# A change to a kernel

A Trainium2 kernel in raw Bass. Each change is traced through the code before it is run; then its result is given, and at the end why.

## The inputs

From the reference program:

~~~python
kernel_name = 'mk_adj_resnorm_d4_adj_64_3a7f29'
~~~

The reference program's inputs, by name, type and shape:

~~~text
x: float32 [3327, 64]
adj: float32 [3327, 3327]
L0_gnn_W: float32 [2, 128, 64]
L1_gnn_t: float32 [1]
L2_gnn_weight: float32 [64, 64]
L2_gnn_bias: float32 [64]
L3_gnn_W: float32 [64, 64]
L3_gnn_Theta: float32 [64, 64]
L3_gnn_Wq: float32 [64, 64]
L3_gnn_bq: float32 [64]
L3_gnn_Wv: float32 [64, 64]
L3_gnn_bv: float32 [64]
~~~

## The kernel

This version passes the check below. Parts that the changes do not touch are left out, as marked.

~~~python
from contextlib import ExitStack
import concourse.bass as bass
import numpy as np
from concourse import mybir
F32 = mybir.dt.float32
BF16 = mybir.dt.bfloat16
I16 = mybir.dt.int16
I8 = mybir.dt.int8
F8 = mybir.dt.float8e4
ALU = mybir.AluOpType
ACT = mybir.ActivationFunctionType
X = mybir.AxisListType.X
# ... lines 13 to 15 left out
D = 64
P = 128
NB = (N + P - 1) // P
NP = NB * P
HALF = NP // 2
# ... lines 21 to 23 left out
BANK = 512
# ... lines 25 to 43 left out
DECAY_SHIFT = 27
MARK = 1 << 14
THETA0, THETA_MAX, LAM = 0.000244, 0.0003, 0.1
EARLY_WEIGHTS = ["w0_agg", "w0_self", "w1_agg", "w1_self", "decay_w"]
LATE_WEIGHTS = ["hyper_w", "theta", "value_w", "query_w"]
# ... lines 49 to 76 left out
def part_of_row(name, k):
    row = NB - 1 - k if name.startswith("decay") else EARLY_ORDER[name][k]
# ... lines 79 to 89 left out
CHUNKS = [slice(0, 4), slice(4, 8), slice(8, HB)]
PARTS = [slice(2 * c.start, 2 * c.stop) for c in CHUNKS]
CHUNK_COLS = [slice(c.start * P, c.stop * P) for c in CHUNKS]
EDGE_ORDER = [h * HB + b for c in CHUNKS for h in range(2) for b in range(HB)[c]]
EARLY_ORDER = {"hop0": EDGE_ORDER, "hop1": EDGE_ORDER[::-1], "ode": EDGE_ORDER}
PART_ORDER = {"hop0": (2, 1, 0), "hop1": (0, 1, 2), "ode": (2, 1, 0)}
EARLY_AT = {0: 7, 1: 6, 2: 4}
EARLY_LNS = 6
# ... lines 98 to 100 left out
ROW_ORDER = {"edge": EDGE_ORDER, "att": list(range(NB)), "cos": OTHER_ROWS + KEPT_ROWS, "down": KEPT_ROWS + OTHER_ROWS,
# ... lines 102 to 106 left out
OWN = HALF - SHARE
SHARED = NB - 2
PRUNES = NB + NB - KEPT_BLOCKS
def late_places():
# ... lines 111 to 113 left out
    for name, _ in PASSES:
# ... lines 115 to 117 left out
        for k, row in enumerate(ROW_ORDER[kind]):
            if kind == "down" and row in resident:
                slot, free = resident[row], None
            else:
# ... lines 122 to 124 left out
                slot = min(homes, key=lambda s: last[s])
                free = last[slot] + 1
                count[slot] += 1
            last[slot] = BASE[name] + k
            places[name, k] = slot, count[slot], free
            if kind == "cos" and row in KEPT_ROWS:
                resident[row] = slot
    return places
LATE_PLACES = late_places()
def piece_place(name, k, c):
# ... lines 135 to 140 stand in the diff
def build_program(nc, adj, adj_t, x_nodes, early_weights, late_weights, rows, bq, consts, decay_consts, x_kept, out):
    ctx = ExitStack()
    with ctx:
        def sb(name, cols, dt):
            return ctx.enter_context(nc.sbuf_tensor(name, [P, cols], dt))
        def sem(name):
            return ctx.enter_context(nc.semaphore(name))
        slots = [sb(f"slot{i}", NP, F32) for i in range(RING)]
        arena = sb("arena", NB * NP // 4, F32)
# ... lines 150 to 152 left out
        shared = sb("shared", 3 * NP + HALF, F32)
# ... lines 154 to 158 left out
        cur = sb("cur", NB * D, F32)
# ... lines 160 to 168 left out
        scr_a = work(NB * D)
        scr_b = work(NB * D)
# ... lines 171 to 188 left out
        early_wt = hats[:, 0:len(EARLY_WEIGHTS) * P]
        W = {n: t[:, i * P:(i + 1) * P] for names, t in ((EARLY_WEIGHTS, early_wt), (LATE_WEIGHTS, wt))
             for i, n in enumerate(names)}
        rowt = sb("rowt", D + 2, F32)
        value_bias, query_bias, decay_bias = rowt[:, 0:D], rowt[:, D:D + 1], rowt[:, D + 1:D + 2]
        cst = sb("cst", 2 * P + 2 * NB, F32)
        ident, twice = cst[:, 0:P], cst[:, P:2 * P]
        real, not_real = cst[:, 2 * P:2 * P + NB], cst[:, 2 * P + NB:2 * P + 2 * NB]
        ident_b = sb("ident_b", P, BF16)
        comp_b = sb("comp_b", NB, BF16)
        zeros_b = sb("zeros_b", P, BF16)
        ones_b = sb("ones_b", BANK, BF16)
        ones32 = sb("ones32", 32, F32)
# ... lines 202 to 208 stand in the diff
        row_rz = sb("row_rz", 3, F32)
        gates = sb("gates", 2, F32)
        negmax = sb("negmax", 3, F32)
        rowsum = sb("rowsum", 3, F32)
        cut = sb("cut", 2, F32)
        eps_t = sb("eps_t", 1, F32)
        ps = ctx.enter_context(nc.psum_tensor("ps", [P, 8 * BANK], F32))
        def bank(b, cols=BANK, at=0):
            return ps[:, b * BANK + at:b * BANK + at + cols]
        def node_psum(first):
            return blocks3(ps[:, first * BANK:first * BANK + NB * D])
# ... lines 220 to 229 left out
        def halves(t):
            return t.rearrange("p (h n) -> p h n", h=2)
# ... lines 232 to 235 left out
        def of_part(t, c):
            return blocks3(t)[:, PARTS[c]]
# ... lines 238 to 242 left out
        def part_small(t, c):
            return t[:, PARTS[c]]
        def part_spread(t, c):
            return per_node(t)[:, PARTS[c]]
# ... lines 247 to 252 left out
        const_loaded = sem("const_loaded")
# ... lines 254 to 256 left out
        consts_cast = sem("consts_cast")
# ... lines 258 to 281 left out
        part_squared = sem("part_squared")
# ... lines 283 to 314 left out
        reduction_ready = sem("reduction_ready")
# ... lines 316 to 320 left out
        part_sum = sem("part_sum")
        all_sum = sem("all_sum")
# ... lines 323 to 332 left out
        edeg_read = sem("edeg_read")
        turned_psum = sem("turned_psum")
# ... lines 335 to 341 stand in the diff
        up_last = sem("up_last")
        stored = sem("stored")
        block = ctx.enter_context(nc.Block())
        def place_of(name, k):
# ... lines 346 to 348 left out
            if BASE[name] < EARLY:
                order, loads = EARLY_PLACES[name]
                s = order[k % EARLY_RING]
# ... lines 352 to 357 stand in the diff
            return slot
        def slot_of(name, k):
            return place_of(name, k)[0]
        def products_of(name):
            return att_prod if name.startswith("att") else prod
        @block.sync
        def _(sp):
# ... lines 365 to 371 stand in the diff
                sp.dma_start(rowt[:, D:D + 2], bq).then_inc(late_loaded, 16)
                sp.dma_start(decay_rows, decay_consts).then_inc(late_loaded, 16)
            def early_stream(name):
                for k in range(EARLY_RING if name in RESIDENT else 0, NB):
                    row = EARLY_ORDER[name][k]
                    if name == "hop0" and k == 2:
# ... lines 378 to 384 stand in the diff
                    free = last_early_use(HALF_HOMES[n // 2]) if n < HALF_RING else BASE["decay0"] + n - HALF_RING
                    sp.wait_ge(block_done, EARLY_RING + free + 1)
                    dst, loaded, _ = place_of(f"decay{q}", k)
                    src = halves(adj_t[(NB - 1 - k) * P:(NB - k) * P, :])[:, :, q * QUART:(q + 1) * QUART]
                    sp.dma_start(halves(dst), src).then_inc(loaded, 16)
            def late_stream(name, source, first=0, last=NB):
                kind, it = name[:-1], int(name[-1])
                for k, row in enumerate(ROW_ORDER[kind]):
                    home, _, free = LATE_PLACES[name, k]
                    if free is None or not first <= k < last:
                        continue
                    sp.wait_ge(block_done, EARLY_RING + free)
                    behind = free - 1 - BASE[f"cos{it}"]
                    if kind in ("cos", "down") and 0 <= behind < SHARED:
                        sp.wait_ge(share_summed, it * SHARED + behind + 1)
                    if name == "edge1" and home > 5 and k < 8:
                        sp.wait_ge(turned_psum, NB)
                    if name == "edge0" and home == 5:
                        sp.wait_ge(decay_used, 4 + 2 * NB)
                    if kind == "down" and home == 4 and k < 6:
                        sp.wait_ge(piece_read, (2 * it + 2) * NB * 4 + 5)
                    if kind == "down" and home == 8 and k < 7:
                        sp.wait_ge(piece_read, (2 * it + 2) * NB * 4 + 5)
                        sp.wait_ge(pruned, it * PRUNES + NB - 1)
                        sp.wait_ge(product_free, (2 * it + 2) * NB + 1)
                    if kind == "down" and home == 5 and k < 7:
# ... lines 411 to 418 stand in the diff
            decay_stream(0, range(NB))
            ahead = 6
            for j in range(ahead):
                decay_stream(1, range(NB)[4 * j:4 * j + 4])
                late_stream("edge0", adj, first=j, last=j + 1)
            decay_stream(1, range(4 * ahead, NB))
            for it in range(2):
                late_stream(f"edge{it}", adj, first=0 if it else ahead)
                if it == 0:
                    sp.wait_ge(part_ready, 3)
                    sp.dma_start(x_kept, cur[:, :]).then_inc(kept, 16)
                    sp.wait_ge(kept, 16)
                    sp.sem_inc(kept_read, 1)
                late_stream(f"att{it}", adj)
                late_stream(f"cos{it}", adj)
                late_stream(f"down{it}", adj)
                if it == 1:
# ... lines 436 to 443 stand in the diff
        @block.gpsimd
        def _(pool):
            pool.memset(zeros_b[:, :], 0.0).then_inc(consts_made, 1)
            pool.memset(ones_b[:, :], 1.0).then_inc(consts_made, 1)
            pool.memset(ones32[:, :], 1.0).then_inc(consts_made, 1)
            pool.memset(start_bits, -float(MARK - NEIGHBOURS * P) / P).then_inc(consts_made, 1)
            pool.memset(eps_t[:, :], LN_EPS).then_inc(consts_made, 1)
            def add_tail(it, k):
                n = it * ADDED + k
                product = halves(att_prod[k % 3])[:, :, TAIL * P:HALF]
# ... lines 454 to 460 left out
                if k:
                    pool.tensor_tensor(tail_sums, tail_sums, tail_product, ALU.add).then_inc(tail_added, 1)
                else:
                    pool.sem_inc(tail_added, 1)
            def cut_of(it, k):
# ... lines 466 to 470 left out
                pool.tensor_scalar(cut[:, one], rowsum[:, one], thresholds(it)[1], small["blocked"][:, at:at + 1],
                                   ALU.mult, ALU.add).then_inc(row_cut, 1)
            def prune_share(it, k):
                product, slot = (halves(t)[:, :, OWN:HALF] for t in (prod[k % 2], slot_of(f"cos{it}", k)[:, :]))
# ... lines 475 to 481 left out
                pool.tensor_tensor(slot, slot, marks, ALU.mult).then_inc(share_pruned, 1)
            def node_softmax(r):
                pool.wait_ge(part_max, r + 1)
                pool.partition_all_reduce(tiny["gmax"][:, :], tiny["pmax"][:, :], P, RMAX).then_inc(all_max, 1)
                pool.wait_ge(part_sum, r + 1)
                pool.partition_all_reduce(tiny["gsum"][:, :], tiny["psum_"][:, :], P, RADD).then_inc(all_sum, 1)
            for it in range(2):
                if it == 0:
                    pool.wait_ge(kept_read, 1)
                for k in range(ADDED):
# ... lines 492 to 500 stand in the diff
        def _(pe):
            pe.sem_inc(block_done, EARLY_RING)
            pe.sem_inc(piece_read, 5)
            pe.sem_inc(product_free, 2)
            pe.sem_inc(decay_used, 4)
# ... lines 506 to 515 stand in the diff
                                      slot[:, h * HALF + o:h * HALF + o + w], start=k == 0)
                    if last_block and c != PART_ORDER[name][2]:
                        last.then_inc(agg_part, 1)
                last.then_inc(block_done, 1)
            def gather(name, k, source, slot):
                row = ROW_ORDER[name[:-1]][k]
# ... lines 522 to 527 stand in the diff
                last.then_inc(block_done, 1)
            def early_fold(n, c, right):
                pe.wait_ge(early_cols[c], n + 1)
                for i, b in enumerate(range(HB)[CHUNKS[c]]):
                    o = early_psum(c)[:, i * P:(i + 1) * P]
                    last = mm(o, agg_f[:, b * P:(b + 1) * P], W[right + "_agg"], stop=False)
                    last = mm(o, xt[:, b * P:(b + 1) * P], W[right + "_self"], start=False)
                last.then_inc(folded, 1)
            def to_nodes(left, right, first):
                for b in range(HB):
                    last = mm(ps[:, first * BANK + b * P:first * BANK + (b + 1) * P], left[:, b * P:(b + 1) * P], right)
                return last
            def to_features(source, first):
# ... lines 541 to 556 left out
            def turn_part(it, c, x_now):
                pe.wait_ge(part_ready, 3 * it + c + 1)
                for b in range(HB)[CHUNKS[c]]:
                    last = pe.transpose(ps[:, 4 * BANK + b * P:4 * BANK + (b + 1) * P], x_now[:, b * P:(b + 1) * P], ident)
                last.then_inc(part_turned, 1)
            def value_part(it, c):
                pe.wait_ge(part_xt, 3 * it + c + 1)
                for b in range(HB)[CHUNKS[c]]:
                    last = mm(ps[:, 4 * BANK + b * P:4 * BANK + (b + 1) * P], xt[:, b * P:(b + 1) * P], W["value_w"])
                last.then_inc(part_value, 1)
            def keep_running(steps):
                for _ in range(steps):
                    mm(bank(0), zeros_b[:, :], ones_b[:, :])
            pe.wait_ge(consts_made, 5)
            for k in range(NB):
                if k == 0:
# ... lines 573 to 582 stand in the diff
            for k in range(NB):
                pe.wait_ge(x_ready, 3 - part_of_row("hop1", k))
                aggregate("hop1", k, cur)
                if k == 0:
                    early_fold(0, 0, "w0")
                elif k == 5:
                    pe.wait_ge(x_ready, 3)
                    to_features(cur[:, :], 4).then_inc(xt_psum, 1)
# ... lines 591 to 594 left out
            keep_running(12)
# ... lines 596 to 617 left out
            pe.wait_ge(consts_cast, 4)
# ... lines 619 to 674 left out
            def product(name, left, right):
# ... lines 676 to 679 left out
                def piece(k, c):
                    buf, ago = piece_place(name, k, c)
                    row = ROW_ORDER[name[:-1]][k]
# ... lines 683 to 724 left out
                if sums:
                    pe.wait_ge(tail_added, (it + 1) * ADDED)
                    for b in range(NB - 2 * TAIL):
# ... lines 728 to 733 stand in the diff
            def turn_sums(it, sums):
                pe.wait_ge(colsum_sbuf, 3 * it + (2 if sums else 3))
                for t in range(SUM_COLS // P):
                    last = pe.transpose(turned_sums[:, t * P:(t + 1) * P], col_rows[:, t * P:(t + 1) * P], ident)
                last.then_inc(colsum_t, 1)
            for it in range(2):
                if it == 1:
                    for c in range(3):
                        fold_part(c, W["theta"], agg_cols[c], 1 if c == 2 else 2)
                    turn_part(1, 0, cur)
                    turn_part(1, 1, cur)
                    value_part(1, 0)
                    turn_part(1, 2, cur)
                    value_part(1, 1)
                def between(k, it=it):
# ... lines 749 to 760 left out
                    if k == 9:
                        pe.wait_ge(value_ready, 3 * it + 3)
                        on_both_partition_halves(W["query_w"], xt, 0).then_inc(query_half, 1)
                    elif k == 11:
                        pe.wait_ge(query_f32, 4 * it + 2)
                        on_both_partition_halves(W["query_w"], xt, 1).then_inc(query_half, 1)
                    elif k == 13:
                        pe.wait_ge(query_f32, 4 * it + 4)
                        pe.wait_ge(hat_ready, it + 1)
                        to_features(scr_b, 4).then_inc(hat_psum, 1)
                    elif k in (15, 17):
                        n = (15, 17).index(k)
                        pe.wait_ge(hat_copied, 5 * it + 1 + 2 * n)
                        on_both_partition_halves(twice, hat_right, n).then_inc(hat_psum, 1)
                    elif k == 19:
                        pe.wait_ge(hat_copied, 5 * it + 5)
# ... lines 777 to 783 stand in the diff
                pe.wait_ge(proj_read, it + 1)
                product(f"att{it}", query, edge_right)
                turn_sums(it, True)
                keep_running(8)
                pe.wait_ge(comp_ready, 2 * it + 1)
                for b in range(HB):
                    for h in range(2):
                        marks = comp_b[:, 2 * b + h:2 * b + h + 1].to_broadcast([P, D])
                        last = mm(ps[h * D:(h + 1) * D, 2 * BANK + b * P:2 * BANK + (b + 1) * P], marks, ident_b[:, :])
# ... lines 793 to 823 left out
                def up_gather(k, it=it):
                    if k == NB - 1:
                        pe.wait_ge(up_last, it + 1)
                    else:
                        pe.wait_ge(up_pruned, it * NB + k + 1)
# ... lines 829 to 842 left out
        def _(act):
# ... lines 844 to 850 left out
            def features(r, first=0):
                act.wait_ge(xt_psum, r + 1)
                act.activation(xt[:, 0:2 * BANK], bank(first, 2 * BANK), ACT.Copy).then_inc(xt_act, 1)
            def root(dst, src, ready, n, done, bias=0.0):
                act.wait_ge(ready, n)
                act.activation(dst, src, ACT.Sqrt, bias=bias).then_inc(done, 1)
            def evac_part(c, source, n_done):
                act.wait_ge(block_done, EARLY_RING + n_done)
                act.activation(agg_f[:, CHUNK_COLS[c]], source[:, CHUNK_COLS[c]], ACT.Copy).then_inc(agg_cols[c], 1)
            def square_part(n, c):
                act.wait_ge(part_centred, n + 1)
                act.activation(of_part(scr_b, c), of_part(scr_a, c), ACT.Square).then_inc(part_squared, 1)
            def root_part(n, c):
                act.wait_ge(part_var, n + 1)
                act.activation(part_small(small["var"][:, :], c), part_small(small["mean"][:, :], c), ACT.Sqrt,
                               bias=eps_t[:, 0:1], scale=1.0 / D).then_inc(part_sd, 1)
            def xt_part(it, c):
                act.wait_ge(part_turned, 3 * it + c + 1)
                cols = CHUNK_COLS[c]
                act.activation(xt[:, cols], ps[:, 4 * BANK + cols.start:4 * BANK + cols.stop], ACT.Copy)\
                    .then_inc(part_xt, 1)
            def early_tanh(n, rank, c, dst, done):
                act.wait_ge(folded, 3 * n + rank + 1)
                act.activation(of_part(dst, c), blocks3(early_psum(c)), ACT.Tanh).then_inc(done, 1)
# ... lines 875 to 935 left out
            for it in range(2):
# ... lines 937 to 947 left out
                act.activation(hat_right, bank(4, HALF), ACT.Copy).then_inc(hat_copied, 1)
# ... lines 949 to 955 left out
                act.activation(edge_right[:, 0:2 * BANK], ps[:, 0:2 * BANK], ACT.Copy).then_inc(evac_act, 1)
                def exps(name, k):
                    bufs = products_of(name)
                    act.wait_ge(negmax_ready, PRODUCTS.index(name) * NB + k + 1)
# ... lines 960 to 964 left out
                def node_exp(r):
                    act.wait_ge(soft_bias, r + 1)
                    act.activation(small["node_e"][:, :], small["node_z"][:, :], ACT.Exp, bias=tiny["ngmax"][:, :],
                                   accum_out=tiny["psum_"][:, :]).then_inc(part_sum, 1)
                act.wait_ge(colsum_psum, 2 * it + 1)
                act.activation(col_rows[:, 0:BANK], bank(6), ACT.Copy).then_inc(colsum_sbuf, 1)
                node_exp(2 * it)
                def sign(k):
                    act.wait_ge(row_cut, it * NB + k + 1)
                    row = ROW_ORDER["cos"][k]
                    act.activation(interleaved(sign_marks[:, row * NP:(row + 1) * NP]), halves(prod[k % 2][:, 0:NP]),
                                   ACT.Sign, bias=cut[:, k % 2:k % 2 + 1], scale=-1.0, saturate=False)                        .then_inc(product_free, 1)
                act.wait_ge(right_ready, 2 * it + 2)
                def sum_share(k):
# ... lines 979 to 982 left out
                    act.activation(halves(share_sink[:, :]), halves(slot_of(f"cos{it}", k)[:, :])[:, :, OWN:HALF], ACT.Copy,
                                   accum_out=small["conn_share"][:, at:at + 1]).then_inc(share_summed, 1)
# ... lines 985 to 988 left out
                    sign(k)
                root(small["structural"][:, :], small["edeg"][:, :], deg_sq, it + 1, deg_rt)
# ... lines 991 to 996 stand in the diff
                        if pair == 1:
                            act.wait_ge(agg_psum, 4 * it + 4)
                        elif pair:
                            act.wait_ge(up_pruned, it * NB + 2 * (pair - 1))
                        act.activation(turned[pair % 2][:, cols],
                                       ps[:, 4 * BANK:4 * BANK + HALF].bitcast(I16)[:, cols], ACT.Copy)\
                            .then_inc(turned_sbuf, 1)
                copy_turned(0)
                act.wait_ge(block_done, EARLY_RING + BASE[f"up{it}"])
# ... lines 1006 to 1009 left out
                evac_part(0, ps, BASE[f"up{it}"] + NB)
                evac_part(2, ps, BASE[f"up{it}"] + NB)
                if it == 1:
                    def end_root(c):
                        act.wait_ge(end_var, c + 1)
                        act.activation(part_small(small["var"][:, :], c), part_small(small["conn"][:, :], c), ACT.Sqrt)\
                            .then_inc(part_sd, 1)
                    def blocks_of(c):
                        return range(PARTS[c].start, PARTS[c].stop)
                    act.wait_ge(end_mean, 1)
                    for b in blocks_of(0):
                        act.activation(scr_b[:, b * D:(b + 1) * D], scr_a[:, b * D:(b + 1) * D], ACT.Square,
                                       bias=small["imp"][:, b:b + 1], accum_out=small["conn"][:, b:b + 1])\
# ... lines 1023 to 1039 stand in the diff
            def link(ins):
                links[0] += 1
                ins.then_inc(dve_chain, 1)
                dve.wait_ge(dve_chain, links[0])
# ... lines 1044 to 1047 left out
            def features(r, first=0):
                dve.wait_ge(xt_psum, r + 1)
                dve.tensor_copy(xt[:, 2 * BANK:HALF], bank(first, HALF - 2 * BANK, 2 * BANK)).then_inc(xt_dve, 1)
            def centre_part(c):
                mean = small["mean"][:, :]
                link(dve.tensor_reduce(part_small(mean, c), of_part(scr_a, c), axis=X, op=ALU.add))
                dve.scalar_tensor_tensor(out=of_part(scr_a, c), in0=part_spread(mean, c), scalar=-1.0 / D,
                                         in1=of_part(scr_a, c), op0=ALU.mult, op1=ALU.add).then_inc(part_centred, 1)
            def var_part(n, c):
                dve.wait_ge(part_squared, n + 1)
# ... lines 1058 to 1068 left out
            def new_x_part(c):
                if c < 2:
                    scale_part(EARLY_LNS + c, c).then_inc(part_ready, 1)
# ... lines 1072 to 1075 left out
            def value_part(it, c):
                dve.wait_ge(part_value, 3 * it + c + 1)
                bias = per_feature(value_bias)[:, PARTS[c]]
                dve.tensor_tensor(of_part(scr_a, c), part_psum(c), bias, ALU.add).then_inc(value_ready, 1)
# ... lines 1080 to 1089 left out
            def drift_part(c):
# ... lines 1091 to 1094 left out
                link(dve.scalar_tensor_tensor(out=mean, in0=part_small(small["rnorm"][:, :], c), scalar=1.0 / D, in1=drift,
                                              op0=ALU.mult, op1=ALU.subtract))
                link(dve.tensor_tensor(mean, mean, drift, ALU.add))
                dve.tensor_tensor(of_part(scr_a, c), of_part(scr_a, c), part_spread(small["mean"][:, :], c),
                                  ALU.subtract).then_inc(part_centred, 1)
            def split_part(c):
                dve.wait_ge(support_psum, 3 - c)
                sup = support3.rearrange("p (b c d) -> p b c d", c=3, d=D)[:, PARTS[c]]
                part = of_part(scr_a, c)
                link(dve.tensor_copy(sup[:, :, 0], blocks3(early_psum(c))))
                link(dve.tensor_tensor(part, blocks3(early_psum(c)), sup[:, :, 0], ALU.subtract))
                link(dve.tensor_copy(sup[:, :, 1], part))
                dve.tensor_tensor(sup[:, :, 2], part, sup[:, :, 1], ALU.subtract).then_inc(support_ready, 1)
# ... lines 1108 to 1118 stand in the diff
            dve.tensor_copy(rest_tri, decay_rows[:, P:2 * P]).then_inc(consts_cast, 1)
            early_evac(1, "hop1")
            dve.wait_ge(x_loaded, 16)
# ... lines 1122 to 1143 left out
            def mask_of(k, q):
                slot = landed(dve, f"decay{q}", k)
                dve.wait_ge(decay_used, q * NB + k + 1)
                dve.tensor_scalar(nbr[(2 * q + k) % 4], slot, 0.0, None, ALU.not_equal).then_inc(block_done, 1)
# ... lines 1148 to 1186 left out
            dve.tensor_scalar(agg_f[:, QUART:HALF], bank(6, QUART), decay_bias, None, ALU.add).then_inc(agg_cols[1], 1)
# ... lines 1188 to 1249 left out
            def node_softmax(r, meanwhile=None):
                dve.tensor_reduce(tiny["pmax"][:, :], small["node_z"][:, :], axis=X, op=ALU.max).then_inc(part_max, 1)
                dve.wait_ge(all_max, r + 1)
                dve.tensor_scalar(tiny["ngmax"][:, :], tiny["gmax"][:, :], -1.0, None, ALU.mult).then_inc(soft_bias, 1)
# ... lines 1254 to 1259 left out
            for it in range(2):
                th_comp, th_edge, th_node = thresholds(it)
                S = {n: t[:, :] for n, t in small.items()}
                dve.tensor_scalar(tiny["query_shift"][:, :], query_bias, D ** -0.5, None, ALU.mult).then_inc(shift_ready, 1)
# ... lines 1264 to 1278 left out
                link(dve.tensor_reduce(S["imp"], blocks3(scr_b), axis=X, op=ALU.add))
                dve.tensor_scalar(S["imp"], S["imp"], 1e-16, None, ALU.max).then_inc(struct_sq, 1)
                dve.wait_ge(struct_done, it + 1)
                link(dve.scalar_tensor_tensor(out=S["imp"], in0=S["structural"], scalar=0.5, in1=real, op0=ALU.mult,
                                              op1=ALU.mult))
                link(dve.tensor_tensor(S["imp"], S["imp"], not_real, ALU.add))
                dve.wait_ge(block_done, EARLY_RING + BASE[f"att{it}"])
                dve.tensor_copy(edge_right[:, 2 * BANK:HALF], ps[:, 2 * BANK:HALF]).then_inc(evac_dve, 1)
# ... lines 1287 to 1296 left out
                dve.tensor_copy(col_rows[:, BANK:SUM_COLS], bank(7, SUM_COLS - BANK)).then_inc(colsum_sbuf, 1)
# ... lines 1298 to 1308 left out
                dve.tensor_scalar(S["blocked"], S["comp"], -HUGE, HUGE, ALU.mult, ALU.add).then_inc(comp_ready, 1)
# ... lines 1310 to 1316 left out
                dve.tensor_copy(hat_right[HI, HALF - 1:HALF], hat_right[HI, HALF - 2:HALF - 1]).then_inc(right_ready, 1)
# ... lines 1318 to 1326 left out
                def prune(k):
                    slot = slot_of(f"cos{it}", k)
                    row = ROW_ORDER["cos"][k]
                    conn = S["conn"][:, place(row):place(row) + 1]
                    if k < SHARED:
# ... lines 1332 to 1334 left out
                        dve.scalar_tensor_tensor(out=own, in0=marks, scalar=0.0, in1=own, op0=ALU.is_le, op1=ALU.mult,
                                                 accum_out=conn).then_inc(pruned, 1)
                    else:
                        dve.wait_ge(row_cut, it * NB + k + 1)
                        dve.scalar_tensor_tensor(out=slot[:, 0:N], in0=prod[k % 2][:, 0:N],
                                                 scalar=cut[:, k % 2:k % 2 + 1], in1=slot[:, 0:N], op0=ALU.is_ge,
                                                 op1=ALU.mult, accum_out=conn).then_inc(pruned, 1)
# ... lines 1342 to 1344 left out
                link(dve.tensor_tensor(S["conn"], S["conn"], S["conn_share"], ALU.add))
                dve.tensor_scalar(S["edeg"], S["conn"], 1e-6, None, ALU.max).then_inc(deg_sq, 1)
                link(dve.tensor_tensor(S["imp"], S["conn"], S["norm"], ALU.mult))
# ... lines 1348 to 1355 left out
                    link(dve.tensor_scalar(S["imp"], S["node_e"], 1.0 / th_node, None, ALU.mult))
                node_softmax(2 * it + 1, degrees)
                link(dve.scalar_tensor_tensor(out=S["imp"], in0=S["imp"], scalar=tiny["gsum"][:, 0:1], in1=S["colsum"],
                                              op0=ALU.is_ge, op1=ALU.mult))
                for b in (slice(NB - KEPT_BLOCKS, NB), slice(0, NB - KEPT_BLOCKS)):
                    dve.tensor_tensor(blocks3(cur[:, :])[:, b], blocks3(xw[:, :])[:, b], per_node(S["imp"])[:, b], ALU.mult)\
                        .then_inc(down_ready, 1)
                def down(k):
                    slot = halves(landed(dve, f"down{it}", k)[:, :])
                    row = ROW_ORDER["down"][k]
                    dve.scalar_tensor_tensor(out=slot, in0=interleaved(signs[:, row * NP:(row + 1) * NP]), scalar=0.0,
                                             in1=slot, op0=ALU.is_le, op1=ALU.mult).then_inc(pruned, 1)
                for k in range(KEPT_BLOCKS, NB):
                    down(k)
                    if k == KEPT_BLOCKS + 1:
                        on_column_sums(2 * it + 1, lambda sums, of: dve.tensor_scalar(
                            of(S["edeg"]), sums, 1e-6, None, ALU.max)).then_inc(edeg_read, 1)
# ... lines 1373 to 1384 stand in the diff
                        return
                    dve.scalar_tensor_tensor(out=slot, in0=marks,
                                             scalar=0.0, in1=slot, op0=ALU.is_le, op1=ALU.mult).then_inc(up_pruned, 1)
                def normalise(c):
                    dve.wait_ge(agg_psum, 4 * it + c + 1)
                    dve.tensor_tensor(blocks3(cur[:, :])[:, chunk_of(c)], node_psum(4)[:, chunk_of(c)],
                                      per_node(S["edeg"])[:, chunk_of(c)], ALU.mult).then_inc(up_ready, 1)
                up(0)
                normalise(0)
                up(1)
# ... lines 1395 to 1403 left out
                dve.wait_ge(block_done, EARLY_RING + BASE[f"up{it}"] + NB)
                dve.tensor_copy(agg_f[:, CHUNK_COLS[1]], ps[:, CHUNK_COLS[1]]).then_inc(agg_cols[1], 1)
                if it == 0:
                    for c in range(3):
                        relu_part(3 + c, c, cur[:, :]).then_inc(part_ready, 1)
            def kept_part(c):
                mean = part_small(small["mean"][:, :], c)
                dve.wait_ge(part_folded, 7 + c)
                link(dve.scalar_tensor_tensor(out=of_part(scr_a, c), in0=part_psum(c), scalar=0.0, in1=of_part(xw[:, :], c),
                                              op0=ALU.max, op1=ALU.add))
# ... lines 1414 to 1428 stand in the diff
            def inverse_of(c):
# ... lines 1430 to 1448 stand in the diff
    from concourse.bass_utils import run_bass_kernel_spmd
    def f(a):
# ... lines 1451 to 1491 left out
~~~

## The check

Each version is built for the chip and then run in the instruction-level simulator with its race detector on. The run must end, and the outputs must be finite and agree with the reference within bounds. A version can fail by a data race, a semaphore race, a deadlock, NaN or inf, wrong values, a read of memory that it has not written, or a refusal by the build. The simulator fills memory that was never written with NaN and refuses most reads of bytes that still belong to an earlier tile.

## Change 1, to the kernel above

~~~diff
--- before.py
+++ after.py
@@ -135,6 +135,7 @@
     if name.startswith("att"):
         return (4 * k + c) % 3, 3
     return ((0, 2), (1, 2), (2, 5), (0, 3))[c] if k % 2 == 0 else ((1, 3), (2, 3), (0, 3), (1, 3))[c]
+SPLIT_LOADS = ["hop0", "edge0", "up0", "edge1", "up1"]
 def thresholds(it):
     base = THETA0 + (1.0 - np.exp(-LAM * it)) * (THETA_MAX - THETA0)
     return float(base), float(min(base, 0.8)), float(min(base, 0.7))
@@ -202,7 +203,7 @@
         small = {n: sb(n, NB, F32) for n in
                  ("mean", "var", "structural", "colsum", "imp", "comp", "blocked", "norm", "rnorm",
                   "conn", "conn_share", "node_z", "node_e", "dv", "edeg")}
-        tiny = {n: sb(n, 1, F32) for n in ("pmax", "gmax", "ngmax", "psum_", "gsum", "thr", "query_shift", "unused")}
+        tiny = {n: sb(n, 1, F32) for n in ("pmax", "gmax", "ngmax", "psum_", "gsum", "thr", "query_shift", "unused", "unused_root")}
         max4 = sb("max4", 2 * 4, F32)
         share_marks = sb("share_marks", 2 * SHARE, BF16)
         share_sink = sb("share_sink", 2 * SHARE, BF16)
@@ -335,7 +336,11 @@
         turned_sbuf = sem("turned_sbuf")
         up_pruned = sem("up_pruned")
         out_ready = sem("out_ready")
+        root_loaded = sem("root_loaded")
+        first_landed = sem("first_landed")
+        weights_loaded = sem("weights_loaded")
         end_mean = sem("end_mean")
+        ends_scaled = sem("ends_scaled")
         end_squares = sem("end_squares")
         end_var = sem("end_var")
         end_bias = sem("end_bias")
@@ -352,6 +357,8 @@
                 return early_slots[s], early_loaded[s], loads[s] + k // EARLY_RING + (name not in RESIDENT)
             slot, loads, _ = LATE_PLACES[name, k]
             return late_slots[slot], slot_loaded[slot], loads
+        def first_part_landed(eng, name):
+            eng.wait_ge(first_landed, 16 * (SPLIT_LOADS.index(name) + 1))
         def landed(eng, name, k):
             slot, loaded, loads = place_of(name, k)
             eng.wait_ge(loaded, loads * 16)
@@ -365,7 +372,6 @@
             sp.dma_start(xw[:, :], x_nodes).then_inc(x_loaded, 16)
             def early_constants():
                 sp.dma_start(cst[:, :], consts).then_inc(const_loaded, 16)
-                sp.dma_start(early_wt, early_weights).then_inc(const_loaded, 16)
             def late_constants():
                 sp.dma_start(wt[:, :], late_weights).then_inc(late_loaded, 16)
                 sp.dma_start(rowt[:, 0:D], rows).then_inc(late_loaded, 16)
@@ -378,7 +384,12 @@
                         early_constants()
                     sp.wait_ge(block_done, BASE[name] + k + 1)
                     slot, loaded, _ = place_of(name, k)
-                    sp.dma_start(slot[:, :], adj_t[row * P:(row + 1) * P, :]).then_inc(loaded, 16)
+                    if name == "hop0" and k == NB - 1:
+                        for cols, signal in ((slice(BANK, HALF), first_landed), (slice(0, BANK), loaded)):
+                            sp.dma_start(halves(slot[:, :])[:, :, cols], halves(adj_t[row * P:(row + 1) * P, :])[:, :, cols])\
+                                .then_inc(signal, 16)
+                    else:
+                        sp.dma_start(slot[:, :], adj_t[row * P:(row + 1) * P, :]).then_inc(loaded, 16)
             def decay_stream(q, ks):
                 for k in ks:
                     n = q * NB + k
@@ -411,8 +422,14 @@
                         sp.wait_ge(pruned, it * PRUNES + NB)
                         sp.wait_ge(product_free, (2 * it + 2) * NB + 2)
                     slot, loaded, _ = place_of(name, k)
-                    sp.dma_start(slot[:, :], source[row * P:(row + 1) * P, :]).then_inc(loaded, 16)
+                    if name in SPLIT_LOADS and k == NB - 1:
+                        whole = halves(source[row * P:(row + 1) * P, :])
+                        for cols, signal in ((slice(0, 2 * BANK), first_landed), (slice(2 * BANK, HALF), loaded)):
+                            sp.dma_start(halves(slot[:, :])[:, :, cols], whole[:, :, cols]).then_inc(signal, 16)
+                    else:
+                        sp.dma_start(slot[:, :], source[row * P:(row + 1) * P, :]).then_inc(loaded, 16)
             early_stream("hop0")
+            sp.dma_start(early_wt, early_weights).then_inc(weights_loaded, 16)
             late_constants()
             early_stream("hop1")
             early_stream("ode")
@@ -436,8 +453,11 @@
                     sp.wait_ge(down_ready, 4)
                     sp.dma_start(xw[:, :], x_kept).then_inc(kept, 16)
                 late_stream(f"up{it}", adj_t)
-            for c in range(3):
-                sp.wait_ge(out_ready, PARTS[c].stop if c < 2 else PARTS[1].stop + 1)
+            for c in (1, 2, 0):
+                if c == 0:
+                    sp.wait_ge(out_ready, PARTS[0].stop)
+                else:
+                    sp.wait_ge(ends_scaled, c)
                 sp.dma_start(out[:, PARTS[c], :], of_part(cur[:, :], c))\
                     .then_inc(stored, 16)
             sp.wait_ge(stored, 3 * 16)
@@ -492,9 +512,11 @@
                     add_tail(it, k)
                 pool.partition_all_reduce(tiny["unused"][:, :], ones32[:, 0:1], P, RADD).then_inc(reduction_ready, 1)
                 node_softmax(2 * it)
+                pool.tensor_scalar(tiny["unused"][:, :], tiny["gsum"][:, :], 1.0, None, ALU.mult).then_inc(reduction_ready, 1)
                 for k in range(SHARED):
                     cut_of(it, k)
                     prune_share(it, k)
+                pool.wait_ge(reduction_ready, 2 * it + 2)
                 pool.partition_all_reduce(tiny["unused"][:, :], ones32[:, 0:1], P, RADD).then_inc(reduction_loaded, 1)
                 node_softmax(2 * it + 1)
         @block.tensor
@@ -506,10 +528,17 @@
             def mm(o, l, r, start=True, stop=True):
                 return pe.matmul(o, l, r, start=start, stop=stop, skip_group_check=True)
             def aggregate(name, k, source):
-                slot = landed(pe, name, k)
+                in_parts = name == "hop0" and k == NB - 1
+                if in_parts:
+                    first_part_landed(pe, name)
+                    slot = slot_of(name, k)
+                else:
+                    slot = landed(pe, name, k)
                 at = place(EARLY_ORDER[name][k]) * D
                 last_block = k == NB - 1
                 for c in PART_ORDER[name]:
+                    if in_parts and c == 0:
+                        landed(pe, name, k)
                     for o, w in HALF_CHUNKS[c:c + 1 + c // 2]:
                         for h in range(2):
                             last = mm(ps[h * D:(h + 1) * D, o:o + w], source[:, at:at + D],
@@ -522,6 +551,8 @@
                 for o, w in HALF_CHUNKS:
                     if name.startswith("up") and k == NB - 1 and o == 2 * BANK:
                         pe.wait_ge(up_pruned, (int(name[-1]) + 1) * NB)
+                    elif name.startswith("edge") and k == NB - 1 and o == 2 * BANK:
+                        landed(pe, name, k)
                     for h in range(2):
                         last = mm(ps[h * D:(h + 1) * D, o:o + w], source[:, place(row) * D:(place(row) + 1) * D],
                                   slot[:, h * HALF + o:h * HALF + o + w], start=k == 0)
@@ -573,10 +604,11 @@
                     pe.wait_ge(x_loaded, 16)
                 aggregate("hop0", k, xw)
                 if k == 5:
-                    pe.wait_ge(const_loaded, 2 * 16)
+                    pe.wait_ge(const_loaded, 16)
                     to_features(xw[:, :], 4).then_inc(xt_psum, 1)
             pe.wait_ge(xt_act, 1)
             pe.wait_ge(xt_dve, 1)
+            pe.wait_ge(weights_loaded, 16)
             early_fold(0, 2, "w0")
             early_fold(0, 1, "w0")
             pe.wait_ge(early_cols[0], 1)
@@ -728,6 +760,8 @@
                         o = b % 2 * TAIL_COLS + b // 2 * P
                         last = mm(added_sums[:, b:b + 1], tail_sums[:, o:o + P], ones32[:, 0:1])
                     last.then_inc(added_psum, 1)
+                else:
+                    keep_running(8)
                 columns(NB - 1)
                 mm(bank(5, 1), zeros_b[:, :], ones_b[:, 0:1]).then_inc(colsum_psum, 1)
                 keep_running(3 if sums else 6)
@@ -777,7 +811,11 @@
                         to_nodes(xt, W["hyper_w"], 4).then_inc(proj_psum, 1)
                 for k in range(NB):
                     pe.wait_ge(value_ready, 3 * it + EDGE_CHUNK[k] + 1)
-                    gather(f"edge{it}", k, scr_a, landed(pe, f"edge{it}", k))
+                    if k == NB - 1:
+                        first_part_landed(pe, f"edge{it}")
+                    else:
+                        landed(pe, f"edge{it}", k)
+                    gather(f"edge{it}", k, scr_a, slot_of(f"edge{it}", k))
                     between(k)
                 pe.wait_ge(evac_act, it + 1)
                 pe.wait_ge(evac_dve, it + 1)
@@ -991,6 +1029,7 @@
                 node_exp(2 * it + 1)
                 act.wait_ge(colsum_psum, 2 * it + 2)
                 act.activation(col_rows, ps[:, 6 * BANK:6 * BANK + SUM_COLS], ACT.Copy).then_inc(colsum_sbuf, 1)
+                act.activation(tiny["unused_root"][:, :], eps_t[:, :], ACT.Sqrt).then_inc(root_loaded, 1)
                 def copy_turned(pair):
                     for g, cols in enumerate((slice(0, 16 * P), slice(16 * P, NP))):
                         act.wait_ge(turned_psum, it * NB + 2 * pair + g + 1)
@@ -1023,17 +1062,18 @@
                             .then_inc(end_squares, 1)
                     square_part(EARLY_LNS + 3, 1)
                     end_root(0)
+                    square_part(EARLY_LNS + 4, 2)
                     act.wait_ge(end_bias, 1)
-                    for b in blocks_of(0):
-                        act.activation(cur[:, b * D:(b + 1) * D], scr_a[:, b * D:(b + 1) * D], ACT.Identity,
-                                       bias=small["imp"][:, b:b + 1], scale=small["var"][:, b:b + 1]).then_inc(out_ready, 1)
+                    def scaled(blocks):
+                        for b in blocks:
+                            act.activation(cur[:, b * D:(b + 1) * D], scr_a[:, b * D:(b + 1) * D], ACT.Identity,
+                                           bias=small["imp"][:, b:b + 1], scale=small["var"][:, b:b + 1])\
+                                .then_inc(out_ready, 1)
+                    scaled(blocks_of(0)[:3])
                     end_root(1)
-                    square_part(EARLY_LNS + 4, 2)
-                    act.wait_ge(end_bias, 2)
-                    for b in blocks_of(1):
-                        act.activation(cur[:, b * D:(b + 1) * D], scr_a[:, b * D:(b + 1) * D], ACT.Identity,
-                                       scale=small["var"][:, b:b + 1]).then_inc(out_ready, 1)
+                    scaled(blocks_of(0)[3:5])
                     end_root(2)
+                    scaled(blocks_of(0)[5:])
         @block.vector
         def _(dve):
             links = [0]
@@ -1108,11 +1148,12 @@
             def ready_part(n, c):
                 scale_part(n, c).then_inc(x_ready, 1)
             link(dve.memset(small["conn_share"][:, :], 0.0))
-            dve.wait_ge(const_loaded, 2 * 16)
+            dve.wait_ge(const_loaded, 16)
             dve.tensor_copy(ident_b[:, :], ident).then_inc(consts_cast, 1)
-            dve.tensor_scalar(W["decay_w"], W["decay_w"], float(1 << DECAY_SHIFT), None, ALU.mult).then_inc(consts_cast, 1)
             features(0, first=4)
             early_evac(0, "hop0")
+            dve.wait_ge(weights_loaded, 16)
+            dve.tensor_scalar(W["decay_w"], W["decay_w"], float(1 << DECAY_SHIFT), None, ALU.mult).then_inc(consts_cast, 1)
             features(1, first=4)
             dve.wait_ge(late_loaded, 4 * 16)
             dve.tensor_copy(tri, decay_rows[:, 0:P]).then_inc(consts_cast, 1)
@@ -1373,12 +1414,18 @@
                         dve.wait_ge(edeg_read, it + 1)
                         link(dve.reciprocal(S["edeg"], S["edeg"]))
                 def up(k):
-                    slot = landed(dve, f"up{it}", k)[:, :]
+                    slot = slot_of(f"up{it}", k)[:, :]
+                    if k == NB - 1:
+                        first_part_landed(dve, f"up{it}")
+                    else:
+                        landed(dve, f"up{it}", k)
                     dve.wait_ge(turned_sbuf, it * NB + k // 2 * 2 + 2)
                     marks = interleaved(turned[k // 2 % 2].bitcast(I8))[:, k % 2]
                     if k == NB - 1:
                         first, rest = (slice(0, 2 * BANK), slice(2 * BANK, HALF))
                         for cols, done in ((first, up_last), (rest, up_pruned)):
+                            if done is up_pruned:
+                                landed(dve, f"up{it}", k)
                             part = halves(slot)[:, :, cols]
                             dve.scalar_tensor_tensor(out=part, in0=halves(marks)[:, :, cols], scalar=0.0, in1=part,
                                                      op0=ALU.is_le, op1=ALU.mult).then_inc(done, 1)
@@ -1414,15 +1461,12 @@
                 link(dve.tensor_reduce(mean, of_part(scr_a, c), axis=X, op=ALU.add))
                 if c == 0:
                     dve.tensor_scalar(part_small(small["imp"][:, :], c), mean, -1.0 / D, None, ALU.mult).then_inc(end_mean, 1)
-                    return
+                elif c == 1:
+                    centre(1)
+            def centre(c):
                 dve.scalar_tensor_tensor(out=of_part(scr_a, c), in0=part_spread(small["mean"][:, :], c), scalar=-1.0 / D,
                                          in1=of_part(scr_a, c), op0=ALU.mult, op1=ALU.add).then_inc(part_centred, 1)
             def var_of(c):
-                if c == 0:
-                    dve.wait_ge(end_squares, PARTS[0].stop)
-                else:
-                    dve.wait_ge(part_squared, EARLY_LNS + 3 + c)
-                    link(dve.tensor_reduce(part_small(small["conn"][:, :], c), of_part(scr_b, c), axis=X, op=ALU.add))
                 var = part_small(small["conn"][:, :], c)
                 dve.scalar_tensor_tensor(out=var, in0=var, scalar=1.0 / D, in1=part_small(small["rnorm"][:, :], c),
                                          op0=ALU.mult, op1=ALU.add).then_inc(end_var, 1)
@@ -1430,19 +1474,28 @@
                 sd = part_small(small["var"][:, :], c)
                 dve.wait_ge(part_sd, EARLY_LNS + 4 + c)
                 return dve.reciprocal(sd, sd)
+            def squares_summed(c):
+                dve.wait_ge(part_squared, EARLY_LNS + 3 + c)
+                link(dve.tensor_reduce(part_small(small["conn"][:, :], c), of_part(scr_b, c), axis=X, op=ALU.add))
+            def out_part(c):
+                link(inverse_of(c))
+                dve.tensor_tensor(of_part(cur[:, :], c), of_part(scr_a, c), part_spread(small["var"][:, :], c), ALU.mult)\
+                    .then_inc(ends_scaled, 1)
             kept_part(0)
             kept_part(1)
             kept_part(2)
+            dve.wait_ge(end_squares, PARTS[0].stop)
             var_of(0)
+            centre(2)
             link(inverse_of(0))
             bias = part_small(small["imp"][:, :], 0)
             dve.tensor_tensor(bias, bias, part_small(small["var"][:, :], 0), ALU.mult).then_inc(end_bias, 1)
+            squares_summed(1)
             var_of(1)
-            inverse_of(1).then_inc(end_bias, 1)
+            squares_summed(2)
             var_of(2)
-            link(inverse_of(2))
-            dve.tensor_tensor(of_part(cur[:, :], 2), of_part(scr_a, 2), part_spread(small["var"][:, :], 2), ALU.mult)\
-                .then_inc(out_ready, 1)
+            out_part(1)
+            out_part(2)
 def kernel(x, adj, L0_gnn_W, L1_gnn_t, L2_gnn_weight, L2_gnn_bias, L3_gnn_W, L3_gnn_Theta, L3_gnn_Wq, L3_gnn_bq,
            L3_gnn_Wv, L3_gnn_bv):
     import concourse.bacc as bacc
~~~

### Trace

1. The hunks in order.
- `SPLIT_LOADS` is a list of five names. `tiny` gains `unused_root`, 4 bytes per partition.
- New semaphores are `root_loaded`, `first_landed`, `weights_loaded` and `ends_scaled`. `first_part_landed` waits on `first_landed`.
- SP moves the `early_wt` load after hop0 and splits the last rows of hop0, edge and up into two DMAs. Output is stored in order 1, 2, 0.
- Pool gets a `tensor_scalar` from `gsum` into `unused`, and a wait on `reduction_ready`.
- PE waits for the split rows part by part, waits on `weights_loaded`, and runs `keep_running(8)` on bank 0 in the `else` of `if sums`.
- ACT gets a dummy Sqrt and a reordered ending. DVE moves the `decay_w` scaling, waits by part in `up`, and has a reordered ending.

2. Do the constant counts still close? `const_loaded` now gets 16 in all, and both printed waits ask for 16. `early_wt` raises `weights_loaded` to 16. PE waits for that before `early_fold(0, 2, "w0")`, and DVE before scaling `W["decay_w"]`. `consts_cast` still gets four increments: `ident_b`, `decay_w`, `tri`, `rest_tri`. SP issues the weights after hop0, whose DMAs wait on `block_done` from aggregates that need no weights. DVE's `features(0)` and `early_evac(0, "hop0")` precede its new wait, so no cycle appears.

3. Is the split hop0 row read early? Its order is (2, 1, 0). Parts 2 and 1 cover columns 512 to HALF, which arrive on `first_landed` ≥ 16. Part 0 covers 0 to 512 and calls `landed` first. The `loaded` semaphore gets one increment of 16 for that row as before, so later load counts are unchanged. PE is the consumer of the resident slot in hop1 and has already waited for both pieces.

4. Edge and up rows: edge0 asks for `first_landed` 32, up0 48, edge1 64, up1 80. SP issues them in that order. Whole streams gated by `block_done` lie between them, so two first parts are not in flight together. `gather` reads [0, 1024) of each half after `first_part_landed`, and calls `landed` at `o == 2 * BANK`. DVE's `up(NB-1)` masks the first columns and calls `landed` before the `up_pruned` part. PE's waits on `up_last` and `up_pruned` follow those writes. Closed.

5. The ending. `part_centred` is raised for part 1 (to 10) in `kept_part(1)` and for part 2 (to 11) by `centre(2)`. ACT's `square_part(9, 1)` asks for 10 and `square_part(10, 2)` for 11. `squares_summed(1)` asks `part_squared` 10, and `squares_summed(2)` asks 11. Could ACT's `square_part(10, 2)`, now before `end_bias`, deadlock? DVE runs `var_of(0)` and `centre(2)` after `end_squares` 8, which ACT has raised by then. Next, `inverse_of(0)` wants `part_sd` 10 from `end_root(0)`, queued before that square. No cycle.

6. Operands of the ending: `mean` of part 2 is linked in `kept_part(2)`. `conn` is linked in `squares_summed`. `var` of parts 1 and 2 is behind `part_sd` 11 and 12, then linked. ACT writes only part 0 of `cur`, eight increments, and SP waits for 8. DVE writes parts 1 and 2, with `ends_scaled` 1 and 2 in one queue's order. Each block and each store agrees.

7. ACT's dummy Sqrt reads `eps_t`, which Pool has set and `root_part` already used, and writes its own new tile. Nothing reads it.

8. Pool. The printed sequence is `node_softmax(2 * it)`, ending in `partition_all_reduce(tiny["gsum"]..., tiny["psum_"]...).then_inc(all_sum, 1)`. Directly after it comes `pool.tensor_scalar(tiny["unused"][:, :], tiny["gsum"][:, :], 1.0, ...)`. Is the read of `gsum` ordered after its write? No line is left out between the two, and no wait on `all_sum` stands there. The GPSIMD page of the Trainium skill says that consecutive Pool instructions are no barrier between the Q7 cores, and that a read of what another core wrote in the preceding instruction needs a wait on its completion semaphore. A reduction across partitions is work of that kind. In trip 0, `all_sum` should be 1 first, and in trip 1 it should be 3. Neither is awaited by Pool here.

9. The same instruction writes `unused`, earlier written by the all-reduce that raises `reduction_ready`. Pool waits on `part_max` and `part_sum` in between, which do not visibly follow `reduction_ready`. The later new `pool.wait_ge(reduction_ready, 2 * it + 2)` asks 2 and 4, and the increments total exactly 2 and 4. That wait orders the next write of `unused`, but comes after the read of `gsum`. A hidden waiter on `reduction_ready` cannot be judged.

10. PE's `keep_running(8)` writes zeros to `bank(0)` before `columns(NB - 1)` for the cos product. Is bank 0 free? `piece_place` uses buffers 0 to 2. In the last row, buffer 0 holds piece 2 for an odd k, or pieces 0 and 3 for an even k. ACT or DVE must evacuate these. The old `keep_running` stood after `columns(NB - 1)`, which needs the pruned last row, hence a read product. The new one stands before that wait. Whether some line among 683 to 724 waits for the last `piece_read` is left out. If no wait covers that read, this is an overwrite and a bank conflict.

11. Weighing: the splits, weight moves and ending close by their counts. Two places do not. The `gsum` read on Pool has its missing wait entirely in printed lines and would be met in trip 0. The bank 0 writes depend on an unseen wait. Both would show first as unordered accesses to the same memory. The remaining doubt is whether the detector orders an all-reduce before the next Pool instruction by itself. The forecast is a data race.

Verdict before the run: it fails with a data race (chance of passing: 36 in 100).

### Result

The version failed with a data race.

~~~text
RaceCondition: Single-core race (core 0)
READ(gsum) without proper synchronization with prior op WRITE(gsum) which is Pool instruction #59, but this READ is only synchronized with Pool instructions through #58.
Prior Instruction I-989 :  PL PartitionAllReduce wait:S[part_sum]>=1 out=[dt.float32@gsum_set:[[1, 128], [1, 1]]] in=[dt.float32@psum__set:[[1, 128], [1, 1]]] isa_opcode=240 verify=True op_name=PartitionAllReduce _channels=128 _reduce_op=ReduceOp.add  update:S[all_sum]++1
Current Instruction I-990 :  PL TensorScalarPtr out=[dt.float32@unused_set:[[1, 128], [1, 1]]] in=[dt.float32@gsum_set:[[1, 128], [1, 1]], 1] op0=AluOpType.mult reverse0=False op1=AluOpType.bypass reverse1=False apply_transpose=False is_tensor_scalar_addr=False is_scalar_tensor_tensor=False is_tensor_tensor_scan=False negate_second_output=False  update:S[reduction_ready]++1
~~~

## Trying a fix

Step 8 found this: I-990, the new `tensor_scalar`, reads `gsum` while Pool is synchronised only through #58, and I-989, the all-reduce that writes it, is #59. A Pool wait on `all_sum` for `2 * it + 1` is needed between them.

~~~diff
--- before.py
+++ after.py
@@ -513,4 +513,5 @@
                 pool.partition_all_reduce(tiny["unused"][:, :], ones32[:, 0:1], P, RADD).then_inc(reduction_ready, 1)
                 node_softmax(2 * it)
+                pool.wait_ge(all_sum, 2 * it + 1)
                 pool.tensor_scalar(tiny["unused"][:, :], tiny["gsum"][:, :], 1.0, None, ALU.mult).then_inc(reduction_ready, 1)
                 for k in range(SHARED):
~~~

`all_sum` rises once per `node_softmax`, so it is 1 and 3 at the new wait, and the all-reduce that raises it is already issued: no deadlock. The next all-reduce into `gsum` follows the existing wait for `reduction_ready` at 2 and 4. The remaining risk is step 10: `keep_running(8)` writes bank 0 before `columns(NB - 1)`, and the first fault stood earlier in the run. A hidden waiter on `reduction_ready` is a smaller doubt. Chance of passing: 77 in 100.

The patched version passed the check.

The run confirms that the wait clears the reported race, and no second fault showed; the patched version was not run on a chip. The patch cures the fault and keeps every part of the change. It gives up only the overlap of Pool's added `tensor_scalar` with the end of the reduction. The added `keep_running(8)` passed in the same run, but was not tested alone.

## Why change 1 failed

Consecutive Pool instructions do not order the Q7 cores among themselves, says the GPSIMD page of the Trainium skill: a read of what another core wrote in the preceding instruction needs a wait on the writer's completion semaphore. For these two instructions the check asks for a wait or an explicit drain between them, on the same engine too.

Before the change, the Pool line after `node_softmax(2 * it)` was the loop over `cut_of` and `prune_share`, and no printed Pool instruction read `gsum`.

The value read goes only into `unused`, which no printed line reads, so a stale read on a chip would likely change no output. The printed lines do not show which core writes which partitions of `gsum` in the all-reduce.

The trace in hindsight. The forecast before the run was right, and step 8 decided it, with the values 1 and 3 that the patch now awaits.

Step 4 is false in "Whole streams gated by `block_done` lie between them": `late_stream` for `up0` is followed directly by `edge1`, so only rows of `edge1` before its last come between those two split rows. The other pairs do have whole streams between them.

Step 10 rested on left-out lines. The patched version keeps that `keep_running(8)` and passes, so the bank 0 doubt is settled for the simulator only. Step 9 looked only at `reduction_ready` for the earlier write of `unused`; it missed that `part_sum` follows `all_max`, which a later Pool instruction raises, so that write is ordered. Step 11's doubt about the detector is settled: it does not order an all-reduce before the next Pool instruction by itself.

To carry over. When a Pool instruction reads what an earlier Pool instruction wrote, as after a `partition_all_reduce`, check that a wait which follows the writer's completion, or an explicit drain, stands before the read. A wait that stands after the read does not cover it, even if the value read is discarded.
